# A change to a kernel

A Trainium2 kernel in Tile for eight cores. Each change is traced through the code before it is run; then its result is given, and at the end why.

## The inputs

From the reference program:

~~~python
kernel_name = 'mk_prb_d1_jaxref_r4_a3a1dd'
~~~

The reference program's inputs, by name, type and shape, before any split over the cores:

~~~text
L0_attn_x: bfloat16 [2, 2048, 256]
L0_attn_Wqk_t: bfloat16 [256, 256]
L0_attn_Wv_t: bfloat16 [256, 256]
L0_attn_Wo_t: bfloat16 [256, 256]
L0_attn_tau_t: bfloat16 [16, 1, 1]
L0_attn_Wqk_c: bfloat16 [256, 256]
L0_attn_Wv_c: bfloat16 [256, 256]
L0_attn_Wo_c: bfloat16 [256, 256]
L0_attn_tau_c: bfloat16 [8, 1, 1]
L0_attn_ln1_w: bfloat16 [256]
L0_attn_ln1_b: bfloat16 [256]
L0_attn_ln2_w: bfloat16 [256]
L0_attn_ln2_b: bfloat16 [256]
L0_attn_gamma1: bfloat16 [256]
L0_attn_gamma2: bfloat16 [256]
L0_ffn_router_W: bfloat16 [256, 8]
L0_ffn_router_b: bfloat16 [8]
L0_ffn_W1: bfloat16 [8, 256, 1024]
L0_ffn_b1: bfloat16 [8, 1024]
L0_ffn_W2: bfloat16 [8, 1024, 256]
L0_ffn_b2: bfloat16 [8, 256]
~~~

## The kernel

This version passes the check below. Parts that the changes do not touch are left out, as marked.

~~~python
import concourse.bass as bass
import concourse.tile as tile
from concourse import mybir
from concourse.libnrt import logical_to_physical_core_id
from concourse.masks import make_identity
from concourse.kernels.custom_comms.operand import get_peer_info
dt = mybir.dt
BF, F32 = dt.bfloat16, dt.float32
A = mybir.AluOpType
AF = mybir.ActivationFunctionType
AX = mybir.AxisListType
EPS = 1e-5
ALL = [list(range(8))]
def input_shard_spec():
    head4 = ("core_b", "hbm")
    return {
        "L0_attn_x": ("core_a", None, None),
        "L0_attn_Wqk_t": (None, head4),
        "L0_attn_Wv_t": (None, head4),
        "L0_attn_tau_t": (head4, None, None),
    }
def kernel(tc, ins, outs):
    nc = tc.nc
    V, S, G, PE, SY = nc.vector, nc.scalar, nc.gpsimd, nc.tensor, nc.sync
    out = outs[0]
    x = ins["L0_attn_x"]
    from contextlib import ExitStack
    es = ExitStack()
    with es:
        cst = es.enter_context(tc.sbuf_pool(name="cst", bufs=1))
        wk = es.enter_context(tc.sbuf_pool(name="wk", bufs=2))
        ep = es.enter_context(tc.sbuf_pool(name="ep", bufs=7))
        wpl = es.enter_context(tc.sbuf_pool(name="wpl", bufs=6))
        dr = es.enter_context(tc.tile_pool(name="dram", bufs=1, space=bass.MemoryType.DRAM))
        sp_ = es.enter_context(tc.psum_pool(name="sps", bufs=3))
        op_ = es.enter_context(tc.psum_pool(name="ops", bufs=1))
        mp_ = es.enter_context(tc.psum_pool(name="mps", bufs=1))
        def chip(arm):
            rank = arm.logical % 8
            return rank, [type(arm.pa).from_phys(logical_to_physical_core_id(arm.logical - rank + r, arm.node_id_4),
                                                 node_id=arm.node_id_4) for r in range(8)]
        def ct(shape, dtype, name):
            return cst.tile(shape, dtype, name=name)
        wide = [True]
        def misc():
            if wide[0]:
                return sp_.tile([128, 1024], F32, name="sm", tag="s")[:, 0:512]
            return mp_.tile([128, 512], F32, name="misc", tag="misc")[:]
        def miscb():
            if wide[0]:
                return sp_.tile([128, 2048], BF, name="smb", tag="s")[:, 0:1024]
            return mp_.tile([128, 1024], BF, name="miscb", tag="misc")[:]
        es.enter_context(tc.manual_schedule(engines={mybir.EngineType.PE, mybir.EngineType.Activation}))
        S.preload_act_table_set("natural_log_exp_and_others")
        idf = ct([128, 128], F32, "idf")
        with tc.high_priority(offset=600):
            make_identity(nc, idf[:])
        idb = ct([128, 128], BF, "idb")
        with tc.high_priority(offset=600):
            G.tensor_copy(idb[:], idf[:])
        epst = ct([128, 1], F32, "epst")
        G.memset(epst[:], EPS)
        warm = ct([128, 512], BF, "warm")
        V.memset(warm[:], 0.0)
        pbat = PE.partition_id() // 4
        vp = V.partition_id() // 4
        vbat, vb4 = vp * 4, vp * 512
        xt = [ct([128, 4, 256], BF, f"xt{P}") for P in range(4)]
        xv = x.rearrange("b (P q p) d -> (b P) p q d", P=4, q=4)
        for q in (0, 2):
            SY.dma_start(out=xt[0][:, q:q + 2], in_=xv[0][:, q:q + 2])
        for P in range(1, 4):
            SY.dma_start(out=xt[P][:], in_=xv[P])
        tau4 = ct([128, 4], BF, "tau4")
        S.dma_start(out=tau4[:], in_=ins["L0_attn_tau_t"].rearrange("h a b -> (a b) h").broadcast_to([128, 4]))
        vec = [ct([4, 128], BF, f"vec{i}") for i in range(2)]
        for i, n in enumerate(("ln1_w", "ln1_b")):
            S.dma_start(out=vec[0][2 * i:2 * i + 2], in_=ins["L0_attn_" + n].rearrange("(k p) -> k p", p=128))
        wq = ct([128, 2, 64], BF, "wq")
        S.dma_start(out=wq[:], in_=ins["L0_attn_Wqk_t"].rearrange("(k p) c -> p k c", p=128))
        wv = ct([128, 2, 64], BF, "wv")
        S.dma_start(out=wv[:], in_=ins["L0_attn_Wv_t"].rearrange("(k p) c -> p k c", p=128))
        pid = SY.partition_id()
        xo = ct([128, 4, 256], BF, "xo")
        SY.dma_start(out=xo[:], in_=x.rearrange("b (P q p) d -> (b q) p P d", P=4, q=4)[bass.ds(pid % 4, 1)][0])
        for i, n in enumerate(("ln2_w", "ln2_b")):
            SY.dma_start(out=vec[1][2 * i:2 * i + 2], in_=ins["L0_attn_" + n].rearrange("(k p) -> k p", p=128))
        rw = ct([128, 2, 8], BF, "rw")
        SY.dma_start(out=rw[:], in_=ins["L0_ffn_router_W"].rearrange("(k p) c -> p k c", p=128))
        rb = ct([128, 8], BF, "rb")
        SY.dma_start(out=rb[:], in_=ins["L0_ffn_router_b"].rearrange("(o c) -> o c", o=1).broadcast_to([128, 8]))
        b1r = ct([64, 128], BF, "b1r")
        SY.dma_start(out=b1r[:], in_=ins["L0_ffn_b1"].rearrange("e (f p) -> (e f) p", p=128))
        b2 = ct([8, 256], BF, "b2")
        SY.dma_start(out=b2[:], in_=ins["L0_ffn_b2"][:, :])
        wqc = ct([128, 2, 256], BF, "wqc")
        SY.dma_start(out=wqc[:], in_=ins["L0_attn_Wqk_c"].rearrange("(k p) c -> p k c", p=128))
        wvc = ct([128, 2, 256], BF, "wvc")
        SY.dma_start(out=wvc[:], in_=ins["L0_attn_Wv_c"].rearrange("(k p) c -> p k c", p=128))
        woc = ct([128, 2, 256], BF, "woc")
        SY.dma_start(out=woc[:], in_=ins["L0_attn_Wo_c"].rearrange("(k p) c -> p k c", p=128))
        gam1 = ct([128, 256], BF, "gam1")
        SY.dma_start(out=gam1[:], in_=ins["L0_attn_gamma1"].rearrange("(o c) -> o c", o=1).broadcast_to([128, 256]))
        gam2 = ct([128, 256], BF, "gam2")
        SY.dma_start(out=gam2[:], in_=ins["L0_attn_gamma2"].rearrange("(o c) -> o c", o=1).broadcast_to([128, 256]))
        tauc = ct([128, 2], BF, "tauc")
        tcv = ins["L0_attn_tau_c"].rearrange("(v k) a b -> k (a b) v", k=4)
        for k in range(4):
            SY.dma_start(out=tauc[32 * k:32 * k + 32], in_=tcv[k].broadcast_to([32, 2]), allow_slow_non_contiguous=True)
        wo = ct([128, 4, 256], BF, "wo")
        V.memset(wo[:], 0.0)
        wov = ins["L0_attn_Wo_t"].rearrange("(R h d) c -> h d R c", h=4, d=16)
        for h in range(4):
            SY.dma_start(out=wo[32 * h:32 * h + 16], in_=wov[h])
        def busy(n):
            if not wt:
                wt.append(mp_.tile([128, 512], F32, name="misc", tag="misc"))
            for _ in range(n):
                PE.matmul(wt[0][:], lhsT=warm[:, 0:128], rhs=warm[:], start=True, stop=True)
        wt = []
        wps = misc()
        for _ in range(15):
            PE.matmul(wps, lhsT=warm[:, 0:128], rhs=warm[:], start=True, stop=True)
        def rsq(out_ap, in_ap, bias=0.0):
            t = wk.tile([128, 4], F32, name="rsqt")
            n = in_ap.shape[1]
            S.activation(t[:, 0:n], in_ap, AF.Ln, bias=bias)
            S.activation(out_ap, t[:, 0:n], AF.Exp, scale=-0.5)
        lnv = ct([128, 8], F32, "lnv")
        def vectors(i):
            pv = miscb()
            PE.transpose(pv[:, 0:4], vec[i][:], idb[0:4, 0:4])
            V.tensor_copy(lnv[:, 4 * i:4 * i + 4], pv[:, 0:4])
        with tc.high_priority(offset=300):
            vectors(0)
        def lnc(i, k):
            return lnv[:, 2 * i + k:2 * i + k + 1]
        lb1 = ct([128, 2, 128], BF, "lb1")
        lb2 = ct([128, 2, 128], BF, "lb2")
        vb = ct([128, 64], F32, "vb")
        def vbias():
            pb = misc()
            for k in range(2):
                PE.matmul(pb[:, 0:64], lhsT=lb1[:, k, :], rhs=wv[:, k, :], start=(k == 0), stop=(k == 1))
            V.tensor_copy(vb[:], pb[:, 0:64])
        LT, RT, VA, LR = [], [], [], []
        for P in range(4):
            LR.append(ct([128, 1024], BF, f"LR{P}"))
            LT.append(LR[P][:, 0:512])
            RT.append(LR[P][:, 512:1024])
            VA.append(ct([128, 4, 4, 32], BF, f"VA{P}"))
            with tc.high_priority(offset=500 if P < 1 else 0):
                G.memset(VA[P][:, :, :, 16:32], 1.0)
        Lx = [ct([128, 4, 4, 32], BF, f"Lx{i}") for i in range(2)]
        Rx = [ct([128, 4, 4, 32], BF, f"Rx{i}") for i in range(2)]
        for i in range(2):
            with tc.high_priority(offset=500):
                G.memset(Lx[i][:, :, :, 16:32], 0.0)
                G.memset(Rx[i][:, :, :, 16:32], 0.0)
# ... lines 160 to 162 left out
        def build_wp():
            stau = ct([128, 4], F32, "stau")
            G.tensor_scalar(stau[:], tau4[:], 1e-18, 0.5, op0=A.max, op1=A.mult)
            S.activation(stau[:], stau[:], AF.Ln)
            S.activation(stau[:], stau[:], AF.Exp, scale=0.5)
            for k in range(2):
                V.scalar_tensor_tensor(
                    wp[:, k, 0:64].rearrange("p (h d) -> p h d", d=16),
                    wq[:, k, :].rearrange("p (h d) -> p h d", d=16), lnc(0, k),
                    stau[:].unsqueeze(2).broadcast_to([128, 4, 16]), op0=A.mult, op1=A.mult)
                V.tensor_scalar(wp[:, k, 64:128], wv[:, k, :], lnc(0, k), None, op0=A.mult)
            for k in range(2):
                S.copy(lb1[:, k, :], lnc(1, k).broadcast_to([128, 128]))
        mark = {}
        def prep(P):
            st = wk.tile([128, 4, 6], F32, name="st")
            mv = wk.tile([128, 4, 2], F32, name="mv")
            with ExitStack() as order:
                if P in mark:
                    order.enter_context(tc.issue_after(mark[P]))
                for q in range(4):
                    V.bn_stats(st[:, q, :], xt[P][:, q, :])
                    V.bn_aggr(mv[:, q, :], st[:, q, :])
            sc = wk.tile([128, 4], F32, name="sc")
            V.tensor_scalar(sc[:], mv[:, :, 1], 1.0 + EPS, EPS * EPS + EPS, op0=A.mult, op1=A.add)
            yield -1
            rsq(sc[:], sc[:])
            nm = wk.tile([128, 4], F32, name="nm")
            V.scalar_tensor_tensor(nm[:], mv[:, :, 0], -1.0, sc[:], op0=A.mult, op1=A.mult)
            z = wk.tile([128, 4, 256], BF, name="z")
            for q in range(4):
                zi = (V if P == 0 and q < 3 else G).tensor_scalar(z[:, q, :], xt[P][:, q, :], sc[:, q:q + 1], nm[:, q:q + 1],
                                                  op0=A.mult, op1=A.add)
                if P == 0 and q == 2:
                    mark[1] = zi.ins
            yield -1
            pz = miscb()
            for q in range(4):
                for k in range(2):
                    PE.transpose(pz[:, k * 512 + q * 128:k * 512 + q * 128 + 128], z[:, q, k * 128:k * 128 + 128], idb[:])
            zT = wk.tile([128, 2, 512], BF, name="zT")
            with ExitStack() as order:
                if P == 1:
                    order.enter_context(tc.issue_after(mark[3]))
                zi = V.tensor_copy(zT[:].rearrange("p k t -> p (k t)"), pz)
            if P == 0:
                mark[2] = zi.ins
            yield 1
            pr = misc()
            for q in range(4):
                for k in range(2):
                    PE.matmul(pr[:, q * 128:q * 128 + 128], lhsT=zT[:, k, q * 128:q * 128 + 128], rhs=wp[:, k, :],
                              start=(k == 0), stop=(k == 1))
            prv = pr.rearrange("p (q c h d) -> p q c h d", q=4, c=2, h=4)
            L, R = Lx[P % 2], Rx[P % 2]
            V.tensor_copy(L[:, :, :, 0:16], prv[:, :, 0])
            sq = wk.tile([128, 16, 16], F32, name="sq")
            Lv = L[:].rearrange("p q h d -> p (q h) d")
            Rv = R[:].rearrange("p q h d -> p (q h) d")
            if P < 1:
                S.copy(R[:, :, :, 0:16], prv[:, :, 0])
            else:
                G.tensor_copy(Rv[:, :, 0:16], Lv[:, :, 0:16])
            V.tensor_tensor(sq[:], Lv[:, :, 0:16], Lv[:, :, 0:16], op=A.mult)
            q2 = wk.tile([128, 16], F32, name="q2")
            V.tensor_reduce(q2[:], sq[:], axis=AX.X, op=A.add)
            V.tensor_scalar(Lv[:, :, 16], q2[:], -0.5, None, op0=A.mult)
            V.scalar_tensor_tensor(Lv[:, :, 17], q2[:], -0.5, Lv[:, :, 16], op0=A.mult, op1=A.subtract)
            ri = V.tensor_copy(Rv[:, :, 18:20], Lv[:, :, 16:18])
            with tc.issue_after(ri.ins):
                V.tensor_tensor(VA[P][:, :, :, 0:16], prv[:, :, 1],
                                vb[:].rearrange("p (h d) -> p h d", h=4).unsqueeze(1).broadcast_to([128, 4, 4, 16]), op=A.add)
            yield 2
            pl = miscb()
            for q in range(4):
                PE.transpose(pl[:, q * 128:q * 128 + 128], L[:, q].rearrange("p h d -> p (h d)"), idb[:])
            for q in range(4):
                PE.transpose(pl[:, 512 + q * 128:512 + q * 128 + 128], R[:, q].rearrange("p h d -> p (h d)"), idb[:])
            if P < 1:
                S.copy(LR[P][:, 512:1024], pl[:, 512:1024])
                mark[3] = mark[4] = mark[5] = V.tensor_copy(LR[P][:, 0:512], pl[:, 0:512]).ins
            else:
                V.tensor_copy(LR[P][:], pl)
        qcb = ct([128, 256], F32, "qcb")
        vcb = ct([128, 2], F32, "vcb")
        wqc2 = ct([128, 2, 256], BF, "wqc2")
        wvc2 = ct([128, 2, 256], BF, "wvc2")
        ones = ct([128, 128], F32, "ones")
        i32 = ct([128, 32], F32, "i32")
        tcs = ct([128, 2], F32, "tcs")
        def tailw():
            vectors(1)
            yield 1
            for k in range(2):
                G.tensor_copy(lb2[:, k, :], lnc(3, k).broadcast_to([128, 128]))
            with tc.issue_after(mark[5]):
                for R4 in range(4):
                    V.tensor_mul(wo[:, R4, :], wo[:, R4, :], gam1[:])
            pb2 = misc()
            for k in range(2):
                PE.matmul(pb2[:, 0:256], lhsT=lb2[:, k, :], rhs=wqc[:, k, :], start=(k == 0), stop=(k == 1))
            V.tensor_copy(qcb[:], pb2[:, 0:256])
            yield 1
            pb3 = misc()
            for m in range(2):
                for k in range(2):
                    PE.matmul(pb3[:, m:m + 1], lhsT=wvc[:, k, m * 128:m * 128 + 128], rhs=lb2[:, k, 0:1],
                              start=(k == 0), stop=(k == 1))
            V.tensor_copy(vcb[:], pb3[:, 0:2])
            for k in range(2):
                V.tensor_scalar(wqc2[:, k, :], wqc[:, k, :], lnc(2, k), None, op0=A.mult)
                V.tensor_scalar(wvc2[:, k, :], wvc[:, k, :], lnc(2, k), None, op0=A.mult)
                V.tensor_mul(woc[:, k, :], woc[:, k, :], gam2[:])
            yield 1
            V.tensor_scalar(tcs[:], tauc[:], 2048.0 ** -0.5, None, op0=A.mult)
            V.tensor_copy(i32[0:32, :], idf[0:32, 0:32])
            for k in range(1, 4):
                V.tensor_copy(i32[32 * k:32 * k + 32, :], idf[32 * k:32 * k + 32, 32 * k:32 * k + 32])
            V.memset(ones[:], 0.0)
            for k in range(4):
                V.memset(ones[32 * k:32 * k + 32, 32 * k:32 * k + 32], 1.0)
        snd = [ct([128, 1024], BF, f"snd{i}") for i in range(2)]
        snT = [ct([128, 16, 32], BF, f"snT{i}") for i in range(2)]
        NB, NO, SL = 16, 7, 64
        W1, W2 = ins["L0_ffn_W1"], ins["L0_ffn_W2"]
        xn = ct([128, 4, 256], F32, "xn")
        xnb = ct([128, 4, 256], BF, "xnb")
        xnT = ct([128, 2, 512], F32, "xnT")
# ... lines 291 to 295 left out
        XD = dr.tile([NB * SL, 256], BF, name="XD")
        YD = dr.tile([NB * SL, 256], BF, name="YD")
# ... lines 298 to 300 left out
        YDv = YD[:].rearrange("(n p) d -> n p d", p=128)
        zero_dma = SY.dma_start(out=XDv, in_=zer[:].unsqueeze(1).broadcast_to([128, NB // 2, 256])).ins
        xg = ct([128, NB // 2, 256], BF, "xg")
        xgT = ct([128, NB // 2, 2, 128], BF, "xgT")
# ... lines 305 to 308 left out
        rwf = ct([128, 2, 8], F32, "rwf")
        G.iota(i8[:], pattern=[[1, 8]], base=0, channel_multiplier=0, allow_small_or_imprecise_dtypes=True)
        G.iota(rk[:], pattern=[[-1, 8]], base=8, channel_multiplier=0, allow_small_or_imprecise_dtypes=True)
        G.memset(oneb[:], 1.0)
        G.affine_select(out=triu[:], in_=oneb[:], pattern=[[1, 128]], compare_op=A.is_gt, fill=0.0, base=0, channel_multiplier=-1)
        wtiles = {}
        worder = [(0, n) for n in range(2)]
        for n in range(0, 8 + NO + 2, 2):
            worder += [(1, m) for m in (n - 2, n - 1) if 0 <= m < 8 + NO]
            worder += [(0, m) for m in (n + 2, n + 3) if m < 8 + NO]
        wdone = min(i for i, (_, n) in enumerate(worder) if n >= 8)
        expert = {}
        def wload(which, n):
            w = wpl.tile([128, 2048], BF, name="w%d" % (which + 1), tag="w%d" % (which + 1))
            src = (W1.rearrange("e (k p) f -> e p k f", p=128), W2.rearrange("e (f p) c -> e p f c", p=128))[which]
            if n >= 8 and n not in expert:
                expert[n] = SY.value_load(exi[0:1, n - 8:n - 7], min_val=0, max_val=7)
            w = w[:].rearrange("p (k f) -> p k f", k=src.shape[2])
            SY.dma_start(out=w, in_=src[n] if n < 8 else src[bass.ds(expert[n], 1)][0])
            wtiles[which, n] = w
        def b3(ap):
            return ap.unsqueeze(2).broadcast_to([128, 4, 8])
        def b4(ap):
            return ap.unsqueeze(1).broadcast_to([128, 4, 8])
        gd = ct([128, 4, 8], F32, "gd")
        sel = ct([128, NO, 8], F32, "sel")
        def router():
            st = wk.tile([128, 4, 6], F32, name="st")
            mv = wk.tile([128, 4, 2], F32, name="mv")
            with tc.issue_after(mark[4]):
                for q in range(4):
                    V.bn_stats(st[:, q, :], xo[:, q, :])
                    V.bn_aggr(mv[:, q, :], st[:, q, :])
            so = ct([128, 4], F32, "so")
            V.tensor_scalar(so[:], mv[:, :, 1], EPS, None, op0=A.add)
            V.tensor_copy(rwf[:], rw[:])
            yield -1
            rsq(so[:], so[:])
            nmo = ct([128, 4], F32, "nmo")
            V.scalar_tensor_tensor(nmo[:], mv[:, :, 0], -1.0, so[:], op0=A.mult, op1=A.mult)
            for q in range(4):
                V.tensor_scalar(xn[:, q, :], xo[:, q, :], so[:, q:q + 1], nmo[:, q:q + 1], op0=A.mult, op1=A.add)
            for q in range(4):
                last = G.tensor_copy(xnb[:, q, :], xn[:, q, :]).ins
            with tc.issue_after(last):
                for i in range(2):
                    G.memset(snd[i][:], 0.0)
                    G.memset(snT[i][:], 0.0)
            yield -1
            for k in range(2):
                pt = misc()
                for q in range(4):
                    PE.transpose(pt[:, q * 128:q * 128 + 128], xn[:, q, k * 128:k * 128 + 128], idf[:])
                V.tensor_copy(xnT[:, k, :], pt)
                yield 1
            lg = ct([128, 4, 8], F32, "lg")
            for q0_ in (0, 2):
                plg = misc()
                for q in (q0_, q0_ + 1):
                    for k in range(2):
# ... lines 369 to 372 left out
                if q0_ == 0:
                    yield 1
            mx = ct([128, 4], F32, "mx")
            V.tensor_reduce(mx[:], lg[:], axis=AX.X, op=A.max)
            V.tensor_tensor(lg[:], lg[:], b3(mx[:]), op=A.subtract)
            sc8 = ct([128, 4, 8], F32, "sc8")
            V.scalar_tensor_tensor(sc8[:], lg[:], 0.0, b4(rk[:]), op0=A.is_ge, op1=A.mult)
            V.tensor_reduce(mx[:], sc8[:], axis=AX.X, op=A.max)
            oh = ct([128, 4, 8], F32, "oh")
            V.tensor_tensor(oh[:], sc8[:], b3(mx[:]), op=A.is_equal)
            ohb = ct([128, 4, 8], BF, "ohb")
            V.tensor_copy(ohb[:], oh[:])
            yield 1
            eg = ct([128, 4, 8], F32, "eg")
            S.activation(eg[:], lg[:], AF.Exp)
# ... lines 388 to 444 left out
            for q in range(4):
# ... lines 446 to 449 left out
                tc.add_manual_dep(si, zero_dma.name, sync, reason="rows are cleared first")
                sc_.append(si)
            rb_ = SY.dma_start(out=xg[:], in_=XDv).ins
            for si in sc_:
                tc.add_manual_dep(rb_, si.name, sync, reason="all rows are in place")
# ... lines 455 to 483 left out
        def moe():
# ... lines 485 to 493 left out
            def up(n):
                w1 = wtiles[0, n]
                hTs[n] = wk.tile([128, 8, SL], BF, name="hT", tag="hT", bufs=6)
                ph = misc()
                for f in range(8):
                    for k in range(2):
                        PE.matmul(ph[:, f * SL:f * SL + SL], lhsT=w1[:, k, f * 128:f * 128 + 128],
                                  rhs=xgT[:, n // 2, k, (n % 2) * SL:(n % 2) * SL + SL], start=(k == 0), stop=(k == 1))
                hb = wk.tile([128, 8, SL], BF, name="hb")
                V.tensor_tensor(hb[:], ph.rearrange("p (f t) -> p f t", f=8),
                                b1T[:, n, :].unsqueeze(2).broadcast_to([128, 8, SL]), op=A.add)
                V.tensor_scalar(hTs[n][:], hb[:], 0.0, None, op0=A.max)
            def down(p):
                py = misc()
                ns = [n for n in (2 * p, 2 * p + 1) if n < 8 + NO]
                for f in range(8):
                    for n in ns:
                        j = n % 2
                        PE.matmul(py[SL * j:SL * j + SL, 0:256], lhsT=hTs[n][:, f, :],
                                  rhs=wtiles[1, n][:, f, :], start=(f == 0), stop=(f == 7), tile_position=(0, SL * j))
                ys = wk.tile([128, 256], BF, name="ys", bufs=4)
                w = SL * len(ns)
                V.tensor_copy(ys[0:w, :], py[0:w, 0:256])
                G.dma_start(out=YDv[p][0:w], in_=ys[0:w, :])
# ... lines 518 to 533 left out
        TPAIRS = []
        TS = {pr_: ct([128, 4, 4, 4, 128], BF, "TS%d%d" % pr_) for pr_ in TPAIRS}
        Scur, Ecur, Ocur = {}, {}, {}
        steps = [(P, J) for P in range(4) for J in range(16) if (J // 4, P) not in TPAIRS]
        def emit_S(k, keep_warm=0):
            P, J = steps[k]
            JP, Jq = J // 4, J % 4
            s = [sp_.tile([128, 1024], F32, name="s", tag="s") for _ in range(2)]
            for _ in range(keep_warm):
                PE.matmul(s[0][:, 0:512], lhsT=warm[:, 0:128], rhs=warm[:], start=True, stop=True)
            for h in (2, 0, 3, 1):
                PE.matmul(s[h // 2][:, (h % 2) * 512:(h % 2) * 512 + 512],
                          lhsT=LT[JP][32 * h:32 * h + 32, Jq * 128:Jq * 128 + 128],
                          rhs=RT[P][32 * h:32 * h + 32, :], start=True, stop=True, tile_position=(32 * h, 0))
            Scur[k] = s
        def emit_exp(k):
            e = [ep.tile([128, 1024], BF, name="e", tag="e") for _ in range(2)]
            for i in range(2):
                S.activation(e[i][:], Scur[k][i][:], AF.Exp)
            Ecur[k] = e
        def emit_AV(k):
            P, J = steps[k]
# ... lines 556 to 558 left out
            if first:
                Ocur[P] = op_.tile([128, 512], F32, name="O", tag="O")
            O = Ocur[P]
# ... lines 562 to 575 left out
        def emit_T(k, half):
            P, J = steps[k]
            JP, Jq = J // 4, J % 4
            tp = miscb()
            for h in range(2):
                for b in range(4):
                    PE.transpose(tp[:, (4 * h + b) * 128:(4 * h + b) * 128 + 128],
                                 Ecur[k][half][:, h * 512 + b * 128:h * 512 + b * 128 + 128], idb[:])
            for h in range(2):
                V.tensor_copy(TS[(P, JP)][:, :, 2 * half + h, Jq, :],
                              tp[:, 512 * h:512 * h + 512].rearrange("p (b j) -> p b j", b=4))
        def finish(P, rcs):
            oT = wk.tile([128, 16, 32], F32, name="oT")
            V.transpose(oT[:].rearrange("p n d -> p (n d)"), Ocur[P][:])
            rcp = wk.tile([128, 16], F32, name="rcp")
# ... lines 591 to 611 left out
            x1 = wk.tile([128, 256], F32, name="x1")
            x1s[P] = x1
            V.tensor_tensor(x1[:], px[:, 0:256], xn[:, P, :], op=A.add)
            st = wk.tile([128, 6], F32, name="st2")
            mv = wk.tile([128, 2], F32, name="mv2")
            V.bn_stats(st[:], x1[:])
            V.bn_aggr(mv[:], st[:])
            sc = wk.tile([128, 1], F32, name="sc2")
            yield 2
            rsq(sc[:], mv[:, 1:2], epst[:])
            z2 = wk.tile([128, 256], BF, name="z2")
            V.tensor_scalar(z2[:], x1[:], mv[:, 0:1], sc[:], op0=A.subtract, op1=A.mult)
            if P < 3:
                V.tensor_tensor(base[:, P, :], base[:, P, :], x1[:], op=A.add)
            yield -1
            pt = miscb()
            for k in range(2):
                PE.transpose(pt[:, k * 128:k * 128 + 128], z2[:, k * 128:k * 128 + 128], idb[:])
            z2T = wk.tile([128, 2, 128], BF, name="z2T")
            V.tensor_copy(z2T[:].rearrange("p k t -> p (k t)"), pt[:, 0:256])
            yield 1
            pq = misc()
            for k in range(2):
                PE.matmul(pq[:, 0:256], lhsT=z2T[:, k, :], rhs=wqc2[:, k, :], start=(k == 0), stop=(k == 1))
            qf = wk.tile([128, 256], BF, name="qf")
            V.tensor_tensor(qf[:], pq[:, 0:256], qcb[:], op=A.add)
            def values():
                for m in range(2):
                    for k in range(2):
                        PE.matmul(pq[:, 256 + m * 128:384 + m * 128], lhsT=wvc2[:, k, m * 128:m * 128 + 128], rhs=z2T[:, k, :],
                                  start=(k == 0), stop=(k == 1))
                for m in range(2):
                    V.tensor_scalar(vT[:, m, P * 128:P * 128 + 128], pq[:, 256 + m * 128:384 + m * 128], vcb[:, m:m + 1], None,
                                    op0=A.add)
            if P < 3:
                values()
            yield 1
            pg = misc()
            for m in range(2):
                for k in range(4):
                    c0 = m * 128 + 32 * k
                    PE.matmul(pg[32 * k:32 * k + 32, m * 32:m * 32 + 32], lhsT=qf[:, c0:c0 + 32], rhs=qf[:, c0:c0 + 32],
                              start=True, stop=True, tile_position=(0, 32 * k))
            gi = V.tensor_tensor(gacc[:], gacc[:], pg[:, 0:64], op=A.add)
            last_gram.append(gi.ins)
            if P == 3:
                values()
                busy(9)
        last_gram, x1s = [], {}
        lanes = []
        def add(prio, g, ready, isprep=False, npe=0):
            lanes.append([prio, ready, g, isprep, npe])
            lanes.sort(key=lambda t: t[0])
        def stage(ln, k):
            try:
                if ln[0] <= 5:
                    with tc.high_priority(offset=40):
                        d = next(ln[2])
                else:
                    d = next(ln[2])
                ln[1] = k + abs(d)
                return d
            except StopIteration:
                lanes.remove(ln)
                return 0
        def advance(k, force=False):
            for ln in list(lanes):
                if ln[4] and ln[1] <= k:
                    ln[4] -= 1
                    stage(ln, k)
                    break
            for ln in list(lanes):
                if not ln[4] and (ln[1] <= k or (force and ln[3])):
                    if stage(ln, k) >= 0:
                        return
        p0, p1 = prep(0), prep(1)
        def first(g):
            with tc.high_priority(offset=400):
                next(g, None)
        first(p0)
        first(p0)
        with tc.high_priority(offset=300):
            build_wp()
        next(p1)
        first(p0)
        with tc.high_priority(offset=300):
            vbias()
        next(p1)
# ... lines 700 to 703 left out
        next(p1)
        wt.clear()
        for which, n in worder[:wdone]:
            wload(which, n)
        wide[0] = False
        add(1, p1, 0, True)
        add(2, prep(2), 0, True, 2)
        add(3, prep(3), 1, True, 2)
        add(5, router(), 3, npe=2)
        add(6, tailw(), 9)
        moe_added = False
        emit_S(0)
        NS = len(steps)
        for k in range(NS):
            P, J = steps[k]
            emit_exp(k)
            if k + 1 < NS:
                need = max(steps[k + 1][0], steps[k + 1][1] // 4)
                while any(0 < l[0] <= need and l[3] for l in lanes):
                    advance(k, force=True)
                emit_S(k + 1)
            advance(k)
            if k >= NS - 4 and not lanes:
                busy(3)
            emit_AV(k)
            if not moe_added and not any(l[0] == 5 for l in lanes) and k > 6:
                add(6, router_b(), k + 1)
                add(7, moe(), max(k, 23))
                moe_added = True
            while k == NS - 1 and any(l[0] > 5 for l in lanes):
                advance(k + 64)
            if k == NS - 1 or steps[k + 1][0] != P:
                add(-1, finish(P, None), k)
        wide[0] = True
        k = NS
        while lanes:
            advance(k)
            k += 1
        with tc.issue_after(last_gram[-1]):
            V.tensor_tensor(base[:, 3, :], base[:, 3, :], x1s[3][:], op=A.add)
        gr = ct([128, 8, 64], F32, "gr")
        with tc.collective(replica_groups=ALL, shared_outs=[gr[:]], sems=1) as cc:
            (sem,) = cc.sems
            cc.remote_dma_broadcast_einops(gr[:], gacc[:], remote_sem=sem, repeat="R p f -> S p R f")
            cc.wait_inc(sem, 16, acquire=[gr[:]])
        Gm = ct([128, 64], F32, "Gm")
        V.tensor_reduce(Gm[:], gr[:, bass.ds(vbat, 4), :].rearrange("p r f -> p f r"), axis=AX.X, op=A.add)
        Gd = ct([128, 2, 32], F32, "Gd")
        V.tensor_tensor(Gd[:], Gm[:].rearrange("p (g d) -> p g d", d=32), i32[:].unsqueeze(1).broadcast_to([128, 2, 32]), op=A.mult)
        pqd = misc()
        PE.matmul(pqd[:, 0:64], lhsT=ones[:], rhs=Gd[:].rearrange("p g d -> p (g d)"), start=True, stop=True)
        busy(8)
        u = ct([128, 2, 32], F32, "u")
        V.scalar_tensor_tensor(u[:].rearrange("p g d -> p (g d)"), Gm[:], -2.0, pqd[:, 0:64], op0=A.mult, op1=A.add)
        V.tensor_tensor(u[:], u[:], tcs[:].unsqueeze(2).broadcast_to([128, 2, 32]), op=A.mult)
        um = ct([128, 2], F32, "um")
        V.tensor_reduce(um[:], u[:], axis=AX.X, op=A.min)
        us = ct([128, 2], F32, "us")
        for m in range(2):
            S.activation(u[:, m, :], u[:, m, :], AF.Exp, bias=um[:, m:m + 1], scale=-1.0, accum_out=us[:, m:m + 1])
        ur = ct([128, 2], F32, "ur")
        V.reciprocal(ur[:], us[:])
        ab = ct([128, 2, 32], BF, "ab")
        V.tensor_tensor(ab[:], u[:], ur[:].unsqueeze(2).broadcast_to([128, 2, 32]), op=A.mult)
        T = ct([128, 2, 256], BF, "T")
        for m in range(2):
            pT = misc()
            for k in range(4):
                sl = slice(32 * k, 32 * k + 32)
                PE.matmul(pT[sl, 0:256], lhsT=ab[sl, m, :], rhs=woc[sl, m, :],
                          start=True, stop=True, tile_position=(32 * k, 32 * k))
            if m:
                S.copy(T[:, m, :], pT[:, 0:256])
            else:
                V.tensor_copy(T[:, m, :], pT[:, 0:256])
        fin = ct([128, 4, 256], BF, "fin")
        for P in range(4):
            pf = misc()
            for m in range(2):
                PE.matmul(pf[:, 0:256], lhsT=vT[:, m, P * 128:P * 128 + 128], rhs=T[:, m, :], start=(m == 0), stop=(m == 1))
            V.tensor_tensor(fin[:, P, :], pf[:, 0:256], base[:, P, :], op=A.add)
        with tc.collective(replica_groups=ALL, shared_outs=[t[:] for t in fr], sems=4) as cc:
            for arm in tc.SwitchCoreId([mybir.EngineType.Pool]):
                rank, pas = chip(arm)
                peer = get_peer_info(arm.pa, pas[0])
                for P in range(4):
                    cc.remote_dma(fr[P][:, rank, :], fin[:, P, :], remote_sem=cc.sems[P],
                                  pid=peer.peer_pid, routing_id=peer.peer_routing_id, dma_engine_mask=peer.peer_dma_mask)
                if rank == 0:
                    total = sum(bin(get_peer_info(pa, pas[0]).peer_dma_mask).count("1") for pa in pas)
                    for P in range(4):
                        cc.wait_inc(cc.sems[P], total, acquire=[fr[P][:]])
        ov = out.rearrange("b (P q p) d -> P b p q d", P=4, q=4)
        for P in range(4):
            for b in range(2):
                (SY if b else S).dma_start(out=ov[P, b], in_=fr[P][:, 4 * b:4 * b + 4])
~~~

## The check

Each version is built for the chip and then run in the instruction-level simulator with its race detector on. The run must end, and the outputs must be finite and agree with the reference within bounds. A version can fail by a data race, a semaphore race, a deadlock, NaN or inf, wrong values, a read of memory that it has not written, or a refusal by the build. The simulator fills memory that was never written with NaN and refuses most reads of bytes that still belong to an earlier tile. Tile gives a tile its slot at its first write; tiles of one tag take their slots in the order in which the code first writes them, while other ready work may be reordered; a deadlock over slots is found when the kernel is built.

## Change 1, to the kernel above

~~~diff
--- before.py
+++ after.py
@@ -59,14 +59,17 @@
         with tc.high_priority(offset=600):
             G.tensor_copy(idb[:], idf[:])
         epst = ct([128, 1], F32, "epst")
-        G.memset(epst[:], EPS)
+        eps2 = ct([128, 1], F32, "eps2")
+        with tc.high_priority(offset=600):
+            G.memset(epst[:], EPS)
+            G.memset(eps2[:], EPS * EPS + EPS)
         warm = ct([128, 512], BF, "warm")
         V.memset(warm[:], 0.0)
         pbat = PE.partition_id() // 4
         vp = V.partition_id() // 4
         vbat, vb4 = vp * 4, vp * 512
         xt = [ct([128, 4, 256], BF, f"xt{P}") for P in range(4)]
-        xv = x.rearrange("b (P q p) d -> (b P) p q d", P=4, q=4)
+        xv = x.rearrange("b (P p q) d -> (b P) p q d", P=4, q=4)
         for q in (0, 2):
             SY.dma_start(out=xt[0][:, q:q + 2], in_=xv[0][:, q:q + 2])
         for P in range(1, 4):
@@ -82,7 +85,7 @@
         S.dma_start(out=wv[:], in_=ins["L0_attn_Wv_t"].rearrange("(k p) c -> p k c", p=128))
         pid = SY.partition_id()
         xo = ct([128, 4, 256], BF, "xo")
-        SY.dma_start(out=xo[:], in_=x.rearrange("b (P q p) d -> (b q) p P d", P=4, q=4)[bass.ds(pid % 4, 1)][0])
+        SY.dma_start(out=xo[:], in_=x.rearrange("b (P p q) d -> (b q) p P d", P=4, q=4)[bass.ds(pid % 4, 1)][0])
         for i, n in enumerate(("ln2_w", "ln2_b")):
             SY.dma_start(out=vec[1][2 * i:2 * i + 2], in_=ins["L0_attn_" + n].rearrange("(k p) -> k p", p=128))
         rw = ct([128, 2, 8], BF, "rw")
@@ -121,11 +124,16 @@
         wps = misc()
         for _ in range(15):
             PE.matmul(wps, lhsT=warm[:, 0:128], rhs=warm[:], start=True, stop=True)
-        def rsq(out_ap, in_ap, bias=0.0):
+        def rsq(out_ap, in_ap, bias, scale=1.0):
             t = wk.tile([128, 4], F32, name="rsqt")
             n = in_ap.shape[1]
-            S.activation(t[:, 0:n], in_ap, AF.Ln, bias=bias)
+            S.activation(t[:, 0:n], in_ap, AF.Ln, bias=bias, scale=scale)
             S.activation(out_ap, t[:, 0:n], AF.Exp, scale=-0.5)
+        def moments(mv, xx):
+            st = wk.tile([128, 4, 6], F32, name="st")
+            for q in range(4):
+                V.bn_stats(st[:, q, :], xx[:, q, :])
+                V.bn_aggr(mv[:, q, :], st[:, q, :])
         lnv = ct([128, 8], F32, "lnv")
         def vectors(i):
             pv = miscb()
@@ -174,39 +182,49 @@
             for k in range(2):
                 S.copy(lb1[:, k, :], lnc(1, k).broadcast_to([128, 128]))
         mark = {}
+        mvg = ct([128, 3, 4, 2], F32, "mvg")
+        scg = ct([128, 3, 4], F32, "scg")
+        def group():
+            with tc.issue_after(mark[3]):
+                for i, xx in enumerate((xt[2], xt[3], xo)):
+                    moments(mvg[:, i], xx)
+            yield -2
+            lv = wk.tile([128, 3, 4], F32, name="lv")
+            S.activation(lv[:, 0:2, :], mvg[:, 0:2, :, 1], AF.Ln, bias=eps2[:], scale=1.0 + EPS)
+            S.activation(lv[:, 2, :], mvg[:, 2, :, 1], AF.Ln, bias=epst[:])
+            S.activation(scg[:], lv[:], AF.Exp, scale=-0.5)
         def prep(P):
-            st = wk.tile([128, 4, 6], F32, name="st")
-            mv = wk.tile([128, 4, 2], F32, name="mv")
-            with ExitStack() as order:
-                if P in mark:
-                    order.enter_context(tc.issue_after(mark[P]))
-                for q in range(4):
-                    V.bn_stats(st[:, q, :], xt[P][:, q, :])
-                    V.bn_aggr(mv[:, q, :], st[:, q, :])
-            sc = wk.tile([128, 4], F32, name="sc")
-            V.tensor_scalar(sc[:], mv[:, :, 1], 1.0 + EPS, EPS * EPS + EPS, op0=A.mult, op1=A.add)
-            yield -1
-            rsq(sc[:], sc[:])
-            nm = wk.tile([128, 4], F32, name="nm")
-            V.scalar_tensor_tensor(nm[:], mv[:, :, 0], -1.0, sc[:], op0=A.mult, op1=A.mult)
+            if P < 2:
+                mv = wk.tile([128, 4, 2], F32, name="mv")
+                with ExitStack() as order:
+                    if P in mark:
+                        order.enter_context(tc.issue_after(mark[P]))
+                    moments(mv, xt[P])
+                yield -1
+                sc = wk.tile([128, 4], F32, name="sc")
+                rsq(sc[:], mv[:, :, 1], eps2[:], 1.0 + EPS)
+            else:
+                mv, sc = mvg[:, P - 2], scg[:, P - 2, :]
             z = wk.tile([128, 4, 256], BF, name="z")
             for q in range(4):
-                zi = (V if P == 0 and q < 3 else G).tensor_scalar(z[:, q, :], xt[P][:, q, :], sc[:, q:q + 1], nm[:, q:q + 1],
-                                                  op0=A.mult, op1=A.add)
+                zi = (V if q < (3, 0, 2, 0)[P] else G).tensor_scalar(z[:, q, :], xt[P][:, q, :], mv[:, q, 0:1], sc[:, q:q + 1],
+                                                                     op0=A.subtract, op1=A.mult)
                 if P == 0 and q == 2:
                     mark[1] = zi.ins
             yield -1
-            pz = miscb()
-            for q in range(4):
-                for k in range(2):
-                    PE.transpose(pz[:, k * 512 + q * 128:k * 512 + q * 128 + 128], z[:, q, k * 128:k * 128 + 128], idb[:])
             zT = wk.tile([128, 2, 512], BF, name="zT")
+            pz, kb = (sp_.tile([128, 2048], BF, name="smb", tag="s")[:], 1024) if P == 0 else (miscb(), 512)
+            for k in range(2):
+                for q in range(4):
+                    PE.transpose(pz[:, k * kb + q * 128:k * kb + q * 128 + 128], z[:, q, k * 128:k * 128 + 128], idb[:])
             with ExitStack() as order:
                 if P == 1:
                     order.enter_context(tc.issue_after(mark[3]))
-                zi = V.tensor_copy(zT[:].rearrange("p k t -> p (k t)"), pz)
-            if P == 0:
-                mark[2] = zi.ins
+                if P == 0:
+                    V.tensor_copy(zT[:, 0, :], pz[:, 0:512])
+                    S.copy(zT[:, 1, :], pz[:, kb:kb + 512])
+                else:
+                    V.tensor_copy(zT[:].rearrange("p k t -> p (k t)"), pz)
             yield 1
             pr = misc()
             for q in range(4):
@@ -229,18 +247,20 @@
             V.tensor_scalar(Lv[:, :, 16], q2[:], -0.5, None, op0=A.mult)
             V.scalar_tensor_tensor(Lv[:, :, 17], q2[:], -0.5, Lv[:, :, 16], op0=A.mult, op1=A.subtract)
             ri = V.tensor_copy(Rv[:, :, 18:20], Lv[:, :, 16:18])
-            with tc.issue_after(ri.ins):
+            with ExitStack() as order:
+                if P < 1:
+                    order.enter_context(tc.issue_after(ri.ins))
                 V.tensor_tensor(VA[P][:, :, :, 0:16], prv[:, :, 1],
                                 vb[:].rearrange("p (h d) -> p h d", h=4).unsqueeze(1).broadcast_to([128, 4, 4, 16]), op=A.add)
             yield 2
-            pl = miscb()
+            pl, kb = (sp_.tile([128, 2048], BF, name="smb", tag="s")[:], 1024) if P == 0 else (miscb(), 512)
             for q in range(4):
                 PE.transpose(pl[:, q * 128:q * 128 + 128], L[:, q].rearrange("p h d -> p (h d)"), idb[:])
             for q in range(4):
-                PE.transpose(pl[:, 512 + q * 128:512 + q * 128 + 128], R[:, q].rearrange("p h d -> p (h d)"), idb[:])
+                PE.transpose(pl[:, kb + q * 128:kb + q * 128 + 128], R[:, q].rearrange("p h d -> p (h d)"), idb[:])
             if P < 1:
-                S.copy(LR[P][:, 512:1024], pl[:, 512:1024])
-                mark[3] = mark[4] = mark[5] = V.tensor_copy(LR[P][:, 0:512], pl[:, 0:512]).ins
+                S.copy(LR[P][:, 0:512], pl[:, 0:512])
+                mark[3] = V.tensor_copy(LR[P][:, 512:1024], pl[:, kb:kb + 512]).ins
             else:
                 V.tensor_copy(LR[P][:], pl)
         qcb = ct([128, 256], F32, "qcb")
@@ -255,7 +275,7 @@
             yield 1
             for k in range(2):
                 G.tensor_copy(lb2[:, k, :], lnc(3, k).broadcast_to([128, 128]))
-            with tc.issue_after(mark[5]):
+            with tc.issue_after(mark[3]):
                 for R4 in range(4):
                     V.tensor_mul(wo[:, R4, :], wo[:, R4, :], gam1[:])
             pb2 = misc()
@@ -269,18 +289,20 @@
                     PE.matmul(pb3[:, m:m + 1], lhsT=wvc[:, k, m * 128:m * 128 + 128], rhs=lb2[:, k, 0:1],
                               start=(k == 0), stop=(k == 1))
             V.tensor_copy(vcb[:], pb3[:, 0:2])
-            for k in range(2):
-                V.tensor_scalar(wqc2[:, k, :], wqc[:, k, :], lnc(2, k), None, op0=A.mult)
-                V.tensor_scalar(wvc2[:, k, :], wvc[:, k, :], lnc(2, k), None, op0=A.mult)
-                V.tensor_mul(woc[:, k, :], woc[:, k, :], gam2[:])
-            yield 1
-            V.tensor_scalar(tcs[:], tauc[:], 2048.0 ** -0.5, None, op0=A.mult)
-            V.tensor_copy(i32[0:32, :], idf[0:32, 0:32])
-            for k in range(1, 4):
-                V.tensor_copy(i32[32 * k:32 * k + 32, :], idf[32 * k:32 * k + 32, 32 * k:32 * k + 32])
-            V.memset(ones[:], 0.0)
-            for k in range(4):
-                V.memset(ones[32 * k:32 * k + 32, 32 * k:32 * k + 32], 1.0)
+            with tc.issue_after(mark[3]):
+                for k in range(2):
+                    V.tensor_scalar(wqc2[:, k, :], wqc[:, k, :], lnc(2, k), None, op0=A.mult)
+                    V.tensor_scalar(wvc2[:, k, :], wvc[:, k, :], lnc(2, k), None, op0=A.mult)
+                    V.tensor_mul(woc[:, k, :], woc[:, k, :], gam2[:])
+            yield 1
+            with tc.issue_after(mark[3]):
+                V.tensor_scalar(tcs[:], tauc[:], 2048.0 ** -0.5, None, op0=A.mult)
+                V.tensor_copy(i32[0:32, :], idf[0:32, 0:32])
+                for k in range(1, 4):
+                    V.tensor_copy(i32[32 * k:32 * k + 32, :], idf[32 * k:32 * k + 32, 32 * k:32 * k + 32])
+                V.memset(ones[:], 0.0)
+                for k in range(4):
+                    V.memset(ones[32 * k:32 * k + 32, 32 * k:32 * k + 32], 1.0)
         snd = [ct([128, 1024], BF, f"snd{i}") for i in range(2)]
         snT = [ct([128, 16, 32], BF, f"snT{i}") for i in range(2)]
         NB, NO, SL = 16, 7, 64
@@ -333,21 +355,9 @@
         gd = ct([128, 4, 8], F32, "gd")
         sel = ct([128, NO, 8], F32, "sel")
         def router():
-            st = wk.tile([128, 4, 6], F32, name="st")
-            mv = wk.tile([128, 4, 2], F32, name="mv")
-            with tc.issue_after(mark[4]):
-                for q in range(4):
-                    V.bn_stats(st[:, q, :], xo[:, q, :])
-                    V.bn_aggr(mv[:, q, :], st[:, q, :])
-            so = ct([128, 4], F32, "so")
-            V.tensor_scalar(so[:], mv[:, :, 1], EPS, None, op0=A.add)
             V.tensor_copy(rwf[:], rw[:])
-            yield -1
-            rsq(so[:], so[:])
-            nmo = ct([128, 4], F32, "nmo")
-            V.scalar_tensor_tensor(nmo[:], mv[:, :, 0], -1.0, so[:], op0=A.mult, op1=A.mult)
-            for q in range(4):
-                V.tensor_scalar(xn[:, q, :], xo[:, q, :], so[:, q:q + 1], nmo[:, q:q + 1], op0=A.mult, op1=A.add)
+            for q in range(4):
+                V.tensor_scalar(xn[:, q, :], xo[:, q, :], mvg[:, 2, q, 0:1], scg[:, 2, q:q + 1], op0=A.subtract, op1=A.mult)
             for q in range(4):
                 last = G.tensor_copy(xnb[:, q, :], xn[:, q, :]).ins
             with tc.issue_after(last):
@@ -643,8 +653,6 @@
                 for m in range(2):
                     V.tensor_scalar(vT[:, m, P * 128:P * 128 + 128], pq[:, 256 + m * 128:384 + m * 128], vcb[:, m:m + 1], None,
                                     op0=A.add)
-            if P < 3:
-                values()
             yield 1
             pg = misc()
             for m in range(2):
@@ -654,8 +662,8 @@
                               start=True, stop=True, tile_position=(0, 32 * k))
             gi = V.tensor_tensor(gacc[:], gacc[:], pg[:, 0:64], op=A.add)
             last_gram.append(gi.ins)
+            values()
             if P == 3:
-                values()
                 busy(9)
         last_gram, x1s = [], {}
         lanes = []
@@ -707,9 +715,10 @@
             wload(which, n)
         wide[0] = False
         add(1, p1, 0, True)
-        add(2, prep(2), 0, True, 2)
-        add(3, prep(3), 1, True, 2)
-        add(5, router(), 3, npe=2)
+        add(0.5, group(), 0, npe=2)
+        add(2, prep(2), 3, True, 1)
+        add(3, prep(3), 4, True, 1)
+        add(5, router(), 5, npe=1)
         add(6, tailw(), 9)
         moe_added = False
         emit_S(0)
@@ -719,7 +728,7 @@
             emit_exp(k)
             if k + 1 < NS:
                 need = max(steps[k + 1][0], steps[k + 1][1] // 4)
-                while any(0 < l[0] <= need and l[3] for l in lanes):
+                while any(l[3] and l[0] <= need for l in lanes):
                     advance(k, force=True)
                 emit_S(k + 1)
             advance(k)
@@ -793,7 +802,7 @@
                     total = sum(bin(get_peer_info(pa, pas[0]).peer_dma_mask).count("1") for pa in pas)
                     for P in range(4):
                         cc.wait_inc(cc.sems[P], total, acquire=[fr[P][:]])
-        ov = out.rearrange("b (P q p) d -> P b p q d", P=4, q=4)
+        ov = out.rearrange("b (P p q) d -> P b p q d", P=4, q=4)
         for P in range(4):
             for b in range(2):
                 (SY if b else S).dma_start(out=ov[P, b], in_=fr[P][:, 4 * b:4 * b + 4])
~~~

### Trace

1. The hunks, in order.
 - `eps2` is a new [128,1] F32 constant, and both eps memsets go to high priority on GpSimd.
 - `xv`, `xo` and `ov` change from `(P q p)` to `(P p q)`.
 - `rsq` gets a required `bias` and a `scale`; `moments` is a new helper using tag `st`.
 - `mvg` [128,3,4,2], `scg` [128,3,4] and a generator `group()` are new; tag `lv` is new.
 - `prep`: P≥2 takes its statistics from `mvg`/`scg`; z uses subtract/mult; for P=0, `pz` and `pl` use a whole two-bank `s` slot with `kb`=1024.
 - In `prep`, `mark[2]`, `mark[4]` and `mark[5]` go, and the VA add is ordered only for P=0.
 - `tailw`: more `issue_after(mark[3])`.
 - `router`: its own statistics are removed.
 - `finish`: `values()` moves behind the gram matmuls `pg` for every P.
 - Lanes: `group` is added at 0.5, ready steps and `npe` change, and the force condition drops `0 <`.

2. Token mapping. Column (q, p) of block P now holds token 512P + 4p + q. `xt` holds it at [p, q], `xo` at [p, P] with q = `pid % 4`, and the store writes `fr[P][:, 4*b:4*b+4]` to p, q of the same map. Load, residual and store use one permutation, and attention over all keys does not depend on key order. Closed by `ov = out.rearrange("b (P p q) d -> P b p q d", P=4, q=4)`.

3. Epsilon operands. `eps2` is written by `G.memset(eps2[:], EPS * EPS + EPS)` before any traced read. The Trainium skill allows an ACTIVATE bias as a [128,1] per-partition operand. `Ln((1+EPS)·var + EPS²+EPS)` equals the former VectorE expression. The printed caller in `finish` passes `epst[:]`, so the required argument is present.

4. P=0 banks. Each `s` slot is 4096 bytes, two banks. With `kb`=1024 in BF the k=1 half starts at byte 2048, the second bank. VectorE reads `pz[:, 0:512]` and ScalarE reads `pz[:, kb:kb+512]`, in different banks. The Trainium skill says two engines collide only on one bank and quadrant, so no conflict. `pl` likewise: the L half at 0 goes to `LR[P][:, 0:512]`, and the R half at `kb` goes to `LR[P][:, 512:1024]`. The halves are right.

5. Does anything read `mvg`/`scg` before `group` writes them? Lanes by hand:
 - k=0: need is 0, no forced prep. `group` has npe 2, emits its moments, yields -2, ready 2. `p1` then stages.
 - k=2: `group` runs again, writes `lv` and `scg`, and ends.
 - k=3: `prep(2)` becomes ready and stages its z, after `scg` was written. 
 - k=4: `prep(3)` stages z, and `prep(2)` its transposes.
 - k=5: `router` reads `mvg[:, 2, q, 0:1]` and `scg[:, 2, q:q+1]`.
 - k=7: need is 2, and `prep(2)` finishes under the force loop before `emit_S(8)`.
 - k=9: `prep(3)` finishes, before k=11 where need becomes 3.
 The reads come after the writes in the trace, and Tile orders them.

6. Is `mark[3]` set when `group` starts? `prep(0)` sets it in its last stage. Lines 700 to 703 are left out, so that stage's call is not visible, but the third `next(p1)` stage reads `mark[3]` in the earlier version too, before the lanes start. The edges run from an earlier VectorE copy to later ones, so they form no cycle. ScalarE in `group` waits on VectorE moments, which wait only on DMAs, `st` slots and that copy.

7. Scalar operands of z and `xn`: mean and scale are both F32 [128,1], so the same-dtype rule for two pointer scalars holds. (x − mean)·scale equals the former x·scale + (−mean·scale) up to rounding. Closed.

8. `finish`, the moved `values()`. The lines in their new order are:
 - `pq = misc()`, two q matmuls into `pq[:, 0:256]`, the `qf` add reading `pq`, 
 - `yield 1`, 
 - `pg = misc()`, eight gram matmuls into `pg`, the `gacc` add, 
 - `values()`: PE matmuls into `pq[:, 256 + m * 128:384 + m * 128]` and VectorE reads of them into `vT`.
 So `pq` is now live across the whole use of `pg`. Formerly, for P<3, `values()` came before the yield, and the last access of `pq` preceded `pg`.

9. Which pool serves these tiles? `misc()` takes `sp_` (3 bufs) only while `wide[0]` is true. `wide[0] = False` stands before the lanes, and `wide[0] = True` comes after the `for k in range(NS)` loop. Here `TPAIRS` is empty, so NS = 64. `finish(0)` is added at k=15, `finish(1)` at k=31 and `finish(2)` at k=47. The stages of `finish(0)` run from k=16 on, well inside the loop. Both its `pq` and its `pg` are therefore `mp_.tile([128, 512], F32, name="misc", tag="misc")`, and `mp_` is `tc.psum_pool(name="mps", bufs=1)`: one slot of one bank.

10. Slots in `finish(0)`. `pq` holds the only `misc` slot from its first q matmul. The release of `pq` depends on all its accessors, which now include the four matmuls and two reads of `values()`. The first write of `pg`, the gram matmul, needs that slot, so it waits for the release. Can PE run the `values()` matmuls first? `tc.manual_schedule(engines={mybir.EngineType.PE, ...})` keeps PE in code order, and the gram matmuls stand before `values()`. The gram matmul waits for the release of `pq`, and that release waits for matmuls queued behind the gram matmul. This is a cycle.

11. Can the cycle be avoided by another lane or slot? The `yield 1` between `qf` and `pg` even lets another lane, such as `router_b` or `moe`, ask for `misc`; that would wait for `pq` in the same way and be queued on PE in front of `values()`. No second buffer exists. Swapping PE order is excluded by the manual schedule. Left-out parts of `finish` lie before `x1`, not between `pq` and `values()`.

12. Is P=3 different? `finish(3)` is added at k = NS−1, and its stages run after `wide[0] = True`. There `pq` and `pg` are two of three `s` slots, so both can live together. That explains why the earlier code called `values()` late only for P=3. The fault is confined to P=0, 1 and 2, and `finish(0)` meets it first.

13. Remaining places. The `tailw` edges only postpone VectorE work behind one early copy. `lv`, `mvg` and `scg` add small buffers. The force condition without `0 <` has no prep lane at or below 0 to catch, since `p0` is not added as a lane. None of these fails on the printed lines.

14. Weighing. The only fault found is the one-slot `misc` cycle in `finish(0)`. It holds on every schedule, because PE order is fixed and the pool has one buffer, and it is met while slots are allocated at build time, before values or races can matter. The forecast is a deadlock over the PSUM slot of `mps`.

Verdict before the run: it deadlocks (chance of passing: 4 in 100).

### Result

The version deadlocked.

~~~text
concourse.bass_interp.DeadlockException: Deadlock detected!
Tile w1_418 (needed by I-419, InstDMACopy from kernel.py::349) is waiting for a slot of tag 'w1' (without tag= or offset=, a tile's tag is its name) of pool 'wpl' (bufs=6); all of that tag's slots are held by w1_398, w1_400, w1_402, w1_404, w1_410, w1_412.
Tile w2_936 (needed by I-937, InstDMACopy from kernel.py::349) is waiting for a slot of tag 'w2' (without tag= or offset=, a tile's tag is its name) of pool 'wpl' (bufs=6); all of that tag's slots are held by w2_406, w2_408, w2_414, w2_416, w2_422, w2_424.
Tile misc_1300 (needed by I-1301, InstMatmult from kernel.py::661) is waiting for a slot of tag 'misc' (without tag= or offset=, a tile's tag is its name) of pool 'mps' (bufs=1); all of that tag's slots are held by misc_1281.
If the tiles on a line above must be live at the same time, raise bufs= for their tag or give some of them another tag.
Core 0, ins I-421, InstDMACopy from kernel.py::349 deadlocked waiting for instruction I-419, InstDMACopy from kernel.py::349 to start in instruction I-421
Core 0, ins I-924, InstDMACopy from kernel.py::349 deadlocked waiting for instruction I-421, InstDMACopy from kernel.py::349 to start in instruction I-924
Core 0, ins I-976, InstDMACopy from kernel.py::349 deadlocked waiting for instruction I-965, InstDMACopy from kernels/tile_own_5
~~~

## Trying a fix

Step 10 found it. Tile misc_1300, needed by I-1301 (InstMatmult, line 661), is `pg`; misc_1281 is `pq`, holding the only slot of pool mps (bufs=1). The waits for w1_418 and w2_936 likely follow. A repair must finish `values()` before `pg` for P below 3.

~~~diff
--- before.py
+++ after.py
@@ -654,4 +654,6 @@
                     V.tensor_scalar(vT[:, m, P * 128:P * 128 + 128], pq[:, 256 + m * 128:384 + m * 128], vcb[:, m:m + 1], None,
                                     op0=A.add)
+            if P < 3:
+                values()
             yield 1
             pg = misc()
@@ -663,6 +665,6 @@
             gi = V.tensor_tensor(gacc[:], gacc[:], pg[:, 0:64], op=A.add)
             last_gram.append(gi.ins)
-            values()
             if P == 3:
+                values()
                 busy(9)
         last_gram, x1s = [], {}
~~~

For P = 0, 1 and 2 every access to `pq` now precedes the first write of `pg`, so the one misc slot can be released. P = 3 keeps its late `values()` with the three `s` slots. No tile is added. The remaining risk is a race or wrong value in the new `group` lane, the split P = 0 copies or left-out lines that the deadlock hid; the printed accesses show none. Chance of passing: 90 in 100.

The patched version passed the check.

The pass bears out the cause and ends the slot cycle. The patch changes nothing of `wpl`, so the waits for `w1_418` and `w2_936` did follow from it. The patched version was not run on a chip. The patch cures the fault but takes back the later `values()` for P below 3, the hunk at fault. "A repair must finish `values()` before `pg`" is too strong: the grams could also write columns 0:64 of `pq`, which the `qf` add has already read. No run tested any one of the other hunks alone.

## Why change 1 failed

The rule comes from the code and the message: a tile that waits for the only slot of its tag cannot be first written by PE ahead of PE work that the slot's holder still needs, because `manual_schedule` keeps PE in code order. Before the change, the kernel ran `values()` for `P < 3` before `pg = misc()`, so every use of `pq` stood ahead of the first gram matmul.

On a chip. The build stops while the instructions are being ordered, so no program exists and nothing reaches a chip.

The trace in hindsight. The forecast was right, by the right cause. Steps 9 and 10 decided it. The recounts of four `values()` matmuls, two reads, eight gram matmuls and NS = 64 hold, as does the lane run in step 5.

Two statements are false. Step 1 says `values()` moves behind the gram matmuls "for every P"; for P=3 it already stood there, as step 12 says, so it moves only for P<3. Step 11 says that the `yield 1` lets another lane ask for `misc` before `pg`; the printed code does not allow it. `advance` returns after a lane that yields 1, no lane has `npe` left by k=16, and `finish`, added at -1, is staged first at the next k. The cycle does not need that claim.

Step 6 rests partly on left-out lines for the stage that sets `mark[3]`. The failing run settles it: `group` and the third stage of `p1` look up `mark[3]` before `finish` is traced, and a missing key would have stopped the Python code there. The patched version passed with all the other hunks in place, so the deadlock hid no second fault that the check can see.

To carry over. When a use of a pool tile is moved past the first write of another tile of the same tag, count the slots live together against `bufs`, with the queue order that the manual schedule fixes and with the pool that the helper selects at that point.
